# A change to a kernel

A Trainium2 kernel in raw Bass. Each change is traced through the code before it is run; then its result is given, and at the end why.

## The inputs

From the reference program:

~~~python
kernel_name = 'mk_conv_attn_hybrid_d4_conv_nhwc128_2ca581'
~~~

The reference program's inputs, by name, type and shape:

~~~text
x: float32 [4, 48, 48, 128]
L0_conv_in_proj_w: float32 [512, 128]
L0_conv_conv_w: float32 [256, 1, 3, 3]
L0_conv_conv_b: float32 [256]
L0_conv_x_proj_w: float32 [4, 40, 256]
L0_conv_dt_proj_w: float32 [4, 256, 8]
L0_conv_dt_proj_b: float32 [4, 256]
L0_conv_A_logs: float32 [1024, 16]
L0_conv_Ds: float32 [1024]
L0_conv_norm_g: float32 [256]
L0_conv_norm_b: float32 [256]
L0_conv_out_proj_w: float32 [128, 256]
L1_conv_kernel: float32 [3, 3, 128, 128]
L1_conv_bias: float32 [128]
L1_conv_offset_w: float32 [3, 3, 128, 18]
L1_conv_offset_b: float32 [18]
L2_attn_Wq: float32 [128, 128]
L2_attn_bq: float32 [128]
L2_attn_Wk: float32 [128, 128]
L2_attn_bk: float32 [128]
L2_attn_Wv: float32 [128, 128]
L2_attn_bv: float32 [128]
L2_attn_Wo: float32 [128, 128]
L2_attn_bo: float32 [128]
L2_ffn_router_w: float32 [128, 8]
L2_ffn_router_b: float32 [8]
L2_ffn_expert_w: float32 [8, 128, 128]
L2_ffn_expert_b: float32 [8, 128]
L3_attn_Wq: float32 [128, 128]
L3_attn_Wk: float32 [128, 128]
L3_attn_Wv: float32 [128, 128]
L3_ffn_sigma: float32 [16]
L3_ffn_phi: float32 [4096, 16]
L3_ffn_M_u: float32 [4, 3, 128, 128]
L3_ffn_M_phi_plus: float32 [4, 16, 128, 128]
L3_ffn_M_phi_minus: float32 [4, 16, 128, 128]
L3_ffn_log_weights: float32 [4]
L3_ffn_gumbel: float32 [4]
~~~

## The kernel

This version passes the check below. Parts that the changes do not touch are left out, as marked.

~~~python
from contextlib import ExitStack
import numpy as np
import concourse.bass as bass
from concourse import mybir
F32 = mybir.dt.float32
BF16 = mybir.dt.bfloat16
F16 = mybir.dt.float16
I32 = mybir.dt.int32
U32 = mybir.dt.uint32
ALU = mybir.AluOpType
ACT = mybir.ActivationFunctionType
AX = mybir.AxisListType
ds = bass.ds
P = 128
NB, HH, WW, C = 4, 48, 48, 128
L = HH * WW
NT = NB * L
BANK = 512
class Steps:
    def __init__(self, eng, sem, base=0):
        self.eng, self.sem, self.base, self.n = eng, sem, base, 0
    def mark(self, ins):
        ins.then_inc(self.sem, 1)
        self.n += 1
    def wait(self):
        self.eng.wait_ge(self.sem, self.base + self.n)
    def link(self, ins):
        self.mark(ins)
        self.wait()
class Semaphores:
    def __init__(self, nc, ctx, prefix):
        self.nc, self.ctx, self.prefix, self.made = nc, ctx, prefix, []
# ... lines 33 to 38 left out
            def _(pool):
                for s in self.made:
                    pool.sem_clear(s)
DI, NS, RK, KD = 256, 16, 8, 4
RC = 384
# ... lines 44 to 46 left out
LB = RC // P
# ... lines 48 to 55 left out
        def sb(name, shape, dt=F32):
            return ctx.enter_context(nc.sbuf_tensor("l0_" + name, shape, dt))
        sem = Semaphores(nc, ctx, "l0_")
        ps = w["psum"]
# ... lines 60 to 70 left out
        ident = sb("ident", [P, P])
# ... lines 72 to 95 left out
        low = cut(28920, 2 * RC).rearrange("p (r l) -> p r l", r=2)
# ... lines 97 to 100 left out
        xres = cut(6912, L)
        yacc = cut(9216, 2 * L).rearrange("p (h l) -> p h l", h=2)
        s_x, s_a, s_v, s_gm, s_px = (sem(n) for n in ("x_loaded", "act_step", "dve_step", "gn_mean", "xin_made"))
        s_cv, s_cs, s_tap, s_mz = (sem(n) for n in ("conv_made", "conv_summed", "tap_added", "pad_zeroed"))
# ... lines 105 to 113 left out
        s_xr, s_st, s_z, s_sg, s_gt, s_mn, s_ce, s_sq, s_vr, s_ln, s_rs, s_sc, s_gy, s_o, s_res = (sem(n) for n in (
            "x_again", "stored", "gate_proj", "gate_sigmoid", "gate_made", "mean", "centred", "squared", "var",
            "log_var", "rstd", "scaled", "gated", "out_made", "residual"))
# ... lines 117 to 125 left out
            def _(sp):
                sp.dma_start(gnx[:], x_in[:, 0:L]).then_inc(s_x, 16)
                for dst, src in loads:
                    sp.dma_start(dst, src).then_inc(s_w, 16)
            @block.gpsimd
            def _(pool):
                pool.memset(xpad[:], 0.0).then_inc(s_st, NRC * 16)
            @block.scalar
            def _(act):
                act.wait_ge(s_w, 16 * len(loads))
                act.activation(A[:], A[:], ACT.Exp).then_inc(s_wc, 1)
            @block.vector
            def _(dve):
                dve.wait_ge(s_w, 16 * len(loads))
                for h in range(2):
                    for t in range(NTE):
                        dve.tensor_scalar(diag[:, h, t, :], ident[:], conv_w[:, h, t:t + 1], None, ALU.mult)
                dve.tensor_reduce(Dsum[:], Dk[:].rearrange("p k h -> p h k"), AX.X, ALU.add)
                dve.memset(low[32:64], 1.0)
                dve.wait_ge(s_wc, 1)
                dve.tensor_scalar(A[:], A[:], -1.0, None, ALU.mult)
# ... lines 147 to 215 left out
                def _(pool):
                    pool.memset(xpad[:], 0.0).then_inc(s_mz, 1)
                    pool.wait_ge(s_st, (b + 1) * NRC * 16)
# ... lines 219 to 554 left out
                def _(sp):
                    sp.dma_start(xres, x_in[:, ds(b * L, L)]).then_inc(s_xr, 16)
                    sp.wait_ge(s_z, (b + 1) * NRC)
                    sp.dma_start(gnx[:], w["x_next"][:, ds(b * L, L)]).then_inc(s_x, 16)
                    for c in range(NRC):
                        col = sp.snap(b * L + c * RC)
                        sp.wait_ge(s_res, b * NRC + c + 1)
                        sp.dma_start(x_out[:, ds(col, RC)], xres[:, c * RC:(c + 1) * RC]).then_inc(s_st, 16)
# ... lines 563 to 676 left out
            def _(sp):
                sp.wait_ge(s_x, 16 * (NB + 1))
                sp.wait_ge(s_st, 16 * NRC * (NB + 1))
# ... lines 680 to 695 left out
        def sb(name, shape, dt=F32):
            return ctx.enter_context(nc.sbuf_tensor("l12_" + name, shape, dt))
        sem = Semaphores(nc, ctx, "l12_")
        ps = w["psum"]
        xres = w["stream"]
        ident = sb("ident", [P, P])
# ... lines 702 to 715 left out
        near, far, low = (sb(n, [P, TB, 2 * TAPS]) for n in ("near", "far", "low"))
        it = sb("it", [P, TB, 2 * TAPS], I32)
        idx = sb("idx", [P, 2, TB, TAPS], U32)
        val = sb("val", [P, 2, TAPS * P])
        xn = sb("xn", [P, 2, L])
        wq, wkv, bq, wo, bo = sb("wq", [P, C]), sb("wkv", [P, 2 * C]), sb("bq", [P, 1]), sb("wo", [P, C]), sb("bo", [P, 1])
        bias_kv, ones_c, heads, cmat = sb("bias_kv", [P, 2 * C]), sb("ones_c", [P, P]), sb("heads", [P, P]), sb("cmat", [P, P])
        sq, rs = sb("sq", [P, CW]), sb("rs", [P, CW])
        kk, kneg, phik = (sb(n, [P, 2, C]) for n in ("kk", "kneg", "phik"))
# ... lines 725 to 736 left out
        s_bank, s_wd, s_ev, s_out, s_res, s_wp = (sem(n) for n in (
            "sum_bank", "weighted", "summed_copied", "out_made", "residual", "weights_spread"))
        s_xs = [sem(f"rows_stored_{r}") for r in range(XR)]
        s_gat = [sem(f"gathered_{r}") for r in range(GB)]
        s_lp, s_ld, s_hp, s_hd, s_sq, s_ln, s_rs, s_kb, s_kn, s_ke, s_qn, s_qe, s_vs, s_mx, s_e, s_st, s_wc, s_dl, s_dr, s_cm = (sem(n) for n in (
            "round_laid", "round_taken", "half_laid", "half_weighted", "squared", "log_var", "rstd", "k_biased", "k_negative", "k_exp",
            "q_negative", "q_exp", "quotient_step", "logits_centred", "logits_exp", "choice_step", "mix_weights", "den_log", "den_inverse", "centring_made"))
# ... lines 744 to 755 left out
        def own(j, c):
            return xn[:, j % 2, c * CW:(c + 1) * CW]
# ... lines 758 to 1249 left out
def normalize(nc, ctx, sem, name, ps, src, dst, ones_c, eps, n=NCK, width=BANK):
    sq = ctx.enter_context(nc.sbuf_tensor(name + "_sq", [P, 2, width], F32))
    rs = ctx.enter_context(nc.sbuf_tensor(name + "_rs", [P, 3, width], F32))
# ... lines 1253 to 1274 left out
        def _(dve):
            for c in range(n + 2):
                if c < n:
                    dve.wait_ge(s_mean, c + 1)
                    dve.tensor_tensor(dst[:, cols(c)], src[:, cols(c)], bank(c % 2), ALU.subtract).then_inc(s_cent, 1)
                if c >= 2:
                    d = c - 2
                    dve.wait_ge(s_rs, d + 1)
                    dve.tensor_tensor(dst[:, cols(d)], dst[:, cols(d)], rs[:, d % 3, :], ALU.mult).then_inc(s_out, 1)
# ... lines 1284 to 1300 left out
def layer2_attention(nc, w, image):
    with ExitStack() as ctx:
        def sb(name, shape, dt=F32):
            return ctx.enter_context(nc.sbuf_tensor("la_" + name, shape, dt))
        sem = Semaphores(nc, ctx, "la_")
        ps = w["psum"]
        xres, xb = w["stream"][:, image * L:(image + 1) * L], sb("xb", [P, L])
        wq, wkv, bq, wo, bo = sb("wq", [P, C]), sb("wkv", [P, 2 * C]), sb("bq", [P, 1]), sb("wo", [P, C]), sb("bo", [P, 1])
        bkv, ones_r = sb("bkv", [1, 2 * C]), sb("ones_r", [1, P])
        ones_c, heads = sb("ones_c", [P, P]), sb("heads", [P, P])
# ... lines 1311 to 1315 left out
        kk, bias_kv = sb("kk", [P, 2, C]), sb("bias_kv", [P, 2 * C])
# ... lines 1317 to 1319 left out
        s_w, s_kv, s_kn, s_ke, s_pk, s_vv, s_acc, s_kvm = (sem(n) for n in (
            "loaded", "kv_made", "k_negative", "k_exp", "phi_k", "v_copied", "kv_summed", "kv_masked"))
        s_q, s_qn, s_qe, s_pq, s_dl, s_dr, s_nd, s_vn, s_o, s_res, s_kb, s_one, s_bs = (sem(n) for n in (
            "q_made", "q_negative", "q_exp", "phi_q", "den_log", "den_inverse", "numden", "normalized", "out", "residual", "k_biased", "ones", "bias_spread"))
        with nc.Block() as block:
            @block.sync
            def _(sp):
                for dst, src in loads:
                    sp.dma_start(dst, src).then_inc(s_w, 16)
            @block.vector
            def _(dve):
                dve.memset(vv[:], 1.0)
                dve.memset(ones_r[:], 1.0).then_inc(s_one, 1)
                dve.wait_ge(s_bs, 1)
                dve.tensor_copy(bias_kv[:], ps[:, 0:2 * C])
            @block.tensor
            def _(pe):
                pe.wait_ge(s_w, 16 * len(loads))
                pe.wait_ge(s_one, 1)
                pe.matmul(ps[:, 0:2 * C], ones_r[:], bkv[:], start=True, stop=True).then_inc(s_bs, 1)
# ... lines 1340 to 1444 left out
def layer2_experts(nc, w, images):
    with ExitStack() as ctx:
        def sb(name, shape, dt=F32):
            return ctx.enter_context(nc.sbuf_tensor("mo_" + name, shape, dt))
        sem = Semaphores(nc, ctx, "mo_")
        ps = w["psum"]
        NI, tiles = len(images), len(images) * TB
        xres, xn = w["stream"][:, images[0] * L:(images[-1] + 1) * L], sb("xn", [P, NI * L])
        rw, rb, rb_all, ones_r = sb("rw", [P, NE]), sb("rb", [1, NE]), sb("rb_all", [P, NE]), sb("ones_r", [1, P])
        ew, eb = sb("ew", [P, NE * C]), sb("eb", [NE, C])
        ones_c, ident, order = sb("ones_c", [P, P]), sb("ident", [P, P]), sb("order", [P, NE])
# ... lines 1456 to 1463 left out
        s_wt, s_wc, s_ex, s_mul, s_half, s_pr, s_o, s_res = (sem(n) for n in (
            "weights_turned", "weights_copied", "experts", "weighted", "halved", "quartered", "mixed", "residual"))
        with nc.Block() as block:
            @block.sync
            def _(sp):
                for dst, src in loads:
                    sp.dma_start(dst, src).then_inc(s_w, 16)
            @block.vector
            def _(dve):
                dve.memset(ones_r[:], 1.0).then_inc(s_one, 1)
                dve.wait_ge(s_bs, 1)
                dve.tensor_copy(rb_all[:], ps[:, 0:NE])
            @block.tensor
            def _(pe):
                pe.wait_ge(s_w, 16 * len(loads))
                pe.wait_ge(s_one, 1)
                pe.matmul(ps[:, 0:NE], ones_r[:], rb[:], start=True, stop=True).then_inc(s_bs, 1)
            @block.gpsimd
            def _(pool):
                pool.wait_ge(s_w, 16 * len(loads))
# ... lines 1484 to 1486 left out
            def _(dve):
                for b in range(NI):
                    dve.wait_ge(s_lg, b + 1)
                    dve.tensor_tensor(lg[:, b * TB:(b + 1) * TB, :], ps[:, BANK * b:BANK * b + TB * NE].rearrange("p (t e) -> p t e", e=NE),
                                      rb_all[:].unsqueeze(1).broadcast_to([P, TB, NE]), ALU.add).then_inc(s_lc, 1)
            @block.tensor
            def _(pe):
                for b in range(NI):
                    for t in range(TB):
                        n = b * TB + t
                        mm = pe.matmul(ps[:, BANK * b + t * NE:BANK * b + (t + 1) * NE], xn[:, n * P:(n + 1) * P], rw[:], start=True, stop=True)
                    mm.then_inc(s_lg, 1)
# ... lines 1499 to 1523 left out
            def _(act):
                act.wait_ge(s_v, 2)
                act.activation(lg[:], lg[:], ACT.Exp).then_inc(s_e, 1)
        with nc.Block() as block:
# ... lines 1528 to 1547 left out
            def _(pool):
                for t in range(tiles):
                    pool.wait_ge(s_mul, t + 1)
                    pool.tensor_tensor(ep[:, t % 3, 0:4], ep[:, t % 3, 0:4], ep[:, t % 3, 4:8], ALU.add).then_inc(s_half, 1)
            @block.scalar
            def _(act):
                for t in range(tiles):
                    act.wait_ge(s_wt, t + 1)
                    if t >= 4:
                        act.wait_ge(s_o, t - 3)
                    act.activation(wT[:, t % 4, :], ps[0:NE, BANK * (6 + t % 2):BANK * (6 + t % 2) + P], ACT.Copy).then_inc(s_wc, 1)
            @block.tensor
            def _(pe):
# ... lines 1561 to 1564 left out
                def mix(t):
                    pe.wait_ge(s_wc, t + 1)
                    pe.wait_ge(s_pr, t + 1)
                    if t >= 2:
                        pe.wait_ge(s_res, t - 1)
                    dst = ps[:, BANK * (4 + t % 2):BANK * (4 + t % 2) + P]
                    pe.matmul(dst, eb[:], wT[:, t % 4, :], start=True, stop=False)
                    for e in range(2):
                        mm = pe.matmul(dst, ep[:, t % 3, e, :], ident[:], start=False, stop=(e == 1))
                    mm.then_inc(s_o, 1)
# ... lines 1575 to 1586 left out
def layer3_attention(nc, w):
    with ExitStack() as ctx:
        def sb(name, shape, dt=F32):
            return ctx.enter_context(nc.sbuf_tensor("ca_" + name, shape, dt))
        sem = Semaphores(nc, ctx, "ca_")
        ps = w["psum"]
        xres, xn, xb = w["stream"], sb("xn", [P, NT]), sb("xb", [P, L])
        wq, wk, wv = sb("wq", [P, C]), sb("wk", [P, C]), sb("wv", [P, C])
        ones_c, ident, mask = sb("ones_c", [P, P]), sb("ident", [P, P]), sb("mask", [P, P])
        q, k, v = sb("q", [P, L]), sb("k", [P, L]), sb("v", [P, TB, C])
        S = sb("S", [P, 3, L])
# ... lines 1598 to 1603 stand in the diff
            "loaded", "x_copied", "projected", "proj_copied", "out_divided", "out_turned"))
        s_s, s_sc, s_nm, s_e, s_v, s_t, s_tc, s_o, s_res, s_fr = (sem(n) for n in (
            "scores", "scores_copied", "row_max", "exp", "dve", "turned", "turned_copied", "out", "residual", "rows_free"))
        with nc.Block() as block:
            @block.sync
            def _(sp):
                for dst, src in loads:
# ... lines 1611 to 1616 stand in the diff
        scale = 1.0 / float(np.sqrt(np.float32(C)))
        with nc.Fori(0, NB) as b:
            with nc.Block() as block:
                @block.vector
                def _(dve):
                    dve.tensor_copy(xb[:], xn[:, ds(b * L, L)]).then_inc(s_xb, 1)
# ... lines 1623 to 1638 left out
                def _(act):
                    for n in range(NPJ):
# ... lines 1641 to 1643 left out
                        if n < 2 * NRC:
                            act.activation((q, k)[n // NRC][:, c * RC:(c + 1) * RC], src, ACT.Copy).then_inc(s_pc, 1)
                        else:
                            tt = (n - 2 * NRC) * 3
                            act.activation(v[:, tt:tt + 3, :].rearrange("p t c -> p (t c)"), src, ACT.Copy).then_inc(s_pc, 1)
            chunks = [(i, o, min(BANK, (i + 1) * P - o)) for i in range(TB) for o in range(0, (i + 1) * P, BANK)]
# ... lines 1650 to 1655 stand in the diff
                        for g in range(first[i], first[i + 1]):
                            _, o, n = chunks[g]
# ... lines 1658 to 1760 left out
KF, KU = 16, 3
HL = L // 2
HB = HL // P
# ... lines 1764 to 1767 left out
def layer3_spectral(nc, w, f_scr, f_sum, out):
    with ExitStack() as ctx:
        def sb(name, shape, dt=F32):
            return ctx.enter_context(nc.sbuf_tensor("st_" + name, shape, dt))
        sem = Semaphores(nc, ctx, "st_")
        ps = w["psum"]
        xres, xn = w["stream"], sb("xn", [P, NT])
        ones_c, ident = sb("ones_c", [P, P]), sb("ident", [P, P])
        sg, lw, gu, order4 = sb("sg", [P, KF]), sb("lw", [P, 4]), sb("gu", [P, 4]), sb("order4", [P, 4])
        t4, u4, wt = sb("t4", [P, 4]), sb("u4", [P, 4]), sb("wt", [P, 4])
        t1, t1b = sb("t1", [P, 1]), sb("t1b", [P, 1])
        mu = sb("mu", [P, 4, KU, C])
        xp = sb("xp", [P, KU - 1 + L])
        xr = sb("xr", [P, 2, HL])
        NX = 2 * (HB + LB) + 2 * 3 * LB + 2
        xt = sb("xt", [P, 2, NX, C], F16)
        mab = sb("mab", [P, 2, 2, 4, C])
        F = sb("F", [P, 2, 2, 2, FW], F16)
# ... lines 1786 to 1793 stand in the diff
        parts_at = FS[0:NF].rearrange("p r o z g x -> p (r o z g x)")
        taps_h, taps_l = (parts_at[:, i * (P + HL):(i + 1) * (P + HL)] for i in range(2))
        sums = mab[0:NF].rearrange("p r a m c -> p (r a m c)")[:, 0:2 * SR].rearrange("p (g x) -> p g x", g=2)
        threes = xr[0:NF].rearrange("p q x -> p (q x)")[:, 0:4 * SETW].rearrange("p (g x) -> p g x", g=4)
        sets_h, sets_l = (parts_at[:, 2 * (P + HL) + i * SETS * SETW:2 * (P + HL) + (i + 1) * SETS * SETW]
                          .rearrange("p (g x) -> p g x", g=SETS) for i in range(2))
        xe_at = (mab[:].rearrange("p r a m c -> p (r a m c)"), Wm[:].rearrange("p r z m c -> p (r z m c)"))
        xe = [flat[:, 0:9 * C].rearrange("p (g e c) -> p g e c", g=3, e=3) for flat in xe_at]
        xf = [flat[:, 9 * C:10 * C] for flat in xe_at]
# ... lines 1803 to 1808 stand in the diff
                 (taps, w["phi"].rearrange("k z x -> (k z) x"))]
# ... lines 1810 to 1815 stand in the diff
                for dst, src in loads:
                    sp.dma_start(dst, src).then_inc(s_w, 16)
                sp.wait_ge(s_th, 2)
                sp.dma_start(f_scr[0], taps_h).then_inc(s_ts, 16)
                sp.dma_start(f_scr[1], taps_l).then_inc(s_ts, 16)
                sp.wait_ge(s_th, 6)
                sp.dma_start(f_sum[0], sets_h).then_inc(s_ts, 16)
                sp.dma_start(f_sum[1], sets_l).then_inc(s_ts, 16)
# ... lines 1824 to 1832 stand in the diff
            def _(dve):
                st = Steps(dve, s_v)
                dve.sem_inc(s_ed, 24)
# ... lines 1836 to 1845 left out
                st.link(dve.tensor_reduce(t1b[:], t4[:], AX.X, ALU.max))
                st.link(dve.tensor_scalar(u4[:], t4[:], t1b[:, 0:1], None, ALU.is_equal))
                st.link(dve.tensor_tensor(u4[:], u4[:], order4[:], ALU.mult))
                st.link(dve.tensor_reduce(t1b[:], u4[:], AX.X, ALU.max))
# ... lines 1850 to 1864 stand in the diff
                tap = taps[:, P:]
                st.mark(dve.tensor_copy(sums[:, 0, 0:RC], tap[:, 0:RC]))
                st.mark(dve.tensor_tensor(sums[:, 0, RC:SR], tap[:, 0:RC], tap[:, RC:SR], ALU.add))
                st.link(dve.tensor_tensor(sums[:, 1, :], tap[:, 0:SR], tap[:, RC:RC + SR], ALU.add))
                st.mark(dve.tensor_tensor(threes[:, 0], tap[:, 0:SETW], tap[:, P:P + SETW], ALU.add))
# ... lines 1870 to 1876 left out
                for at, n, of in ((0, 2, sums[:, :, P:P + SETW]), (2, 4, threes)):
                    dve.tensor_tensor(sets_l[:, at:at + n], of, sets_h[:, at:at + n], ALU.subtract).then_inc(s_th, 1)
                dve.wait_ge(s_tp, 1)
                dve.wait_ge(s_pw, 2)
# ... lines 1881 to 1888 stand in the diff
                act.activation(t4[:], lw[:], ACT.Exp).then_inc(s_e, 1)
                act.activation(sg[:], sg[:], ACT.Sqrt).then_inc(s_pw, 1)
# ... lines 1891 to 1899 stand in the diff
            return slice(at, min(at + LB, NX))
        def turned_of(n):
            return ps[:, BANK * (n % 8):BANK * (n % 8) + (RC if n < NXG - 1 else 2 * P)]
        s_fl, s_kd = ([sem(f"{n}_{r}") for r in range(2)] for n in ("filter_loaded", "filter_done"))
        s_ml, s_ad, s_wm = ([sem(f"{n}_{r}") for r in range(2)] for n in ("matrices_loaded", "matrices_added", "matrices_mixed"))
        s_mm = sem("mixing_step")
        s_cv, s_ea, s_res, s_st = (sem(n) for n in ("convolved", "copied_act", "residual", "stored"))
# ... lines 1907 to 1923 left out
        def totals(p, c):
            return [(m, lo, hi, place(p, lo)) for r0, r1 in rows_of(c) for m, lo, hi in pieces(r0, r1)]
        with nc.Fori(0, NB) as b:
# ... lines 1927 to 1974 left out
                def _(act):
                    for j in range(3):
                        act.activation(xp[:, KU - 1 + 2 * RC * j:KU - 1 + 2 * RC * (j + 1)], xn[:, ds(b * L + 2 * RC * j, 2 * RC)], ACT.Copy).then_inc(s_xp, 1)
                    for n in range(NXG):
                        act.wait_ge(s_tt, b * NXG + n + 1)
                        act.activation(xt[:, 0, blocks_of(n), :].rearrange("p n c -> p (n c)"), turned_of(n),
                                       ACT.Copy, scale=XS).then_inc(s_tc, 1)
            with nc.Block() as block:
# ... lines 1983 to 1985 left out
                def use(i, r):
                    return b * USES[r] + i
# ... lines 1988 to 2007 left out
                def _(pe):
# ... lines 2009 to 2011 left out
                    for p in range(2):
                        for c in range(3):
                            for t in range(KU):
                                for m, lo, hi, o in totals(p, c):
                                    src = xp[:, KU - 1 + p - t + 2 * lo:KU - 1 + p - t + 2 * hi - 1:2]
                                    pe.matmul(ps[:, o:o + hi - lo], mu[:, m, t, :], src, start=False, stop=False,
                                              skip_group_check=True)
# ... lines 2019 to 2022 left out
                    def triangle(u, x0, edge):
# ... lines 2024 to 2032 left out
                    def own(u, at, three, x0, start):
                        r, z, q, shift = shape(u)
                        for i in range(LB):
                            for m, (xpart, fpart) in enumerate(PARTS):
                                mm = pe.matmul(ps[:, at + i * P:at + (i + 1) * P], xt[:, xpart, x0 + LB - 1 - i, :],
                                               FS[:, r, fpart, z, three, shift + i * P:shift + (i + 1) * P],
                                               start=(start and i + m == 0), stop=(i == LB - 1 and m == 2), skip_group_check=True)
                        return mm
                    def pairs(u, tap, group, start):
                        r, z, q, shift = shape(u)
                        for e, d in enumerate((0, 2, 1)):
                            for m, (xpart, fpart) in enumerate(PARTS):
                                mm = pe.matmul(ps[:, PAIR + e * P:PAIR + (e + 1) * P], xt[:, xpart, PAIR0 + (3 * q + group) * 3 + e, :],
# ... lines 2046 to 2058 stand in the diff
                        pairs(u, F[:, :, :, :, 2 * P:], 2, True).then_inc(s_cv, 1)
                    def first(u):
                        triangle(u, u % 2 * HB, PAIR0 + 9 * (u % 2) + 1).then_inc(s_cv, 1)
                    def second(u, copied):
# ... lines 2063 to 2104 stand in the diff
                @block.vector
                def _(dve):
                    def mix_step(kk, i, r, step, total):
                        if step == 0:
                            dve.wait_ge(s_ml[r], use(i, r) * 32 + 32)
                            dve.wait_ge(s_kd[r], b * (KF // 2) + i)
                            dve.tensor_tensor(Wm[:, r, 0], mab[:, r, 0], mab[:, r, 1], ALU.add).then_inc(s_ad[r], 1)
                            dve.tensor_tensor(Wm[:, r, 1], mab[:, r, 0], mab[:, r, 1], ALU.subtract).then_inc(s_ad[r], 1)
                            return
                        m = step - 1
                        if m == 0:
                            dve.wait_ge(s_ad[r], use(i, r) * 2 + 2)
                        else:
                            dve.wait_ge(s_mm, total + 2 * m)
                        for z in range(2):
                            own, weight = Wm[:, r, z, m], mweight[:, ds(kk, 1), z, m:m + 1]
                            if m == 0:
                                ins = dve.tensor_scalar(own, own, weight, None, ALU.mult)
                            else:
                                ins = dve.scalar_tensor_tensor(own, own, weight, Wm[:, r, z, m - 1], ALU.mult, ALU.add)
                            ins.then_inc(s_mm, 1)
                        if m == 3:
                            dve.wait_ge(s_mm, total + 8)
                            dve.sem_inc(s_wm[r], 1)
                    base = b * (KF + 1) * 8
                    for step in range(5):
                        mix_step(0, 0, 0, step, base)
                    with dve.Fori(0, KF // 2) as i:
                        unit = (b * KF + i * 2) * NU
                        for u in range(2 * NU):
                            r, step = u // NU, u % NU * 2
                            at = (unit + u) * 12 + 24
                            second, third = Uc[:, 0, :], Uc[:, 1, :]
                            low_ps, edge_s = ps[:, LOW:LOW + BANK], low_s[:, RC:]
                            dve.wait_ge(s_ea, (unit + u) * 4 + 3)
                            dve.tensor_tensor(low_s[:, P:2 * P], low_s[:, P:2 * P], edge_s, ALU.add).then_inc(s_ed, 1)
# ... lines 2141 to 2161 stand in the diff
                            if step + 1 < 5:
                                mix_step(i * 2 + r + 1, i + r, 1 - r, step + 1, base + (i * 2 + r + 1) * 8)
                    for r in range(2):
                        dve.wait_ge(s_kd[r], (b + 1) * (KF // 2))
                    for p in range(2):
                        for lo, hi, src in ((0, RC, ps[:, 2 * p * BANK:2 * p * BANK + RC]),
                                            (RC, 2 * RC, ps[:, (2 * p + 1) * BANK:(2 * p + 1) * BANK + RC]),
                                            (2 * RC, 2 * RC + 2 * P, ps[:, 2 * p * BANK:2 * (p + 1) * BANK].rearrange("p (o x) -> p o x", o=2)[:, :, RC:]),
                                            (2 * RC + 2 * P, HL, ps[:, 4 * BANK + p * P:4 * BANK + (p + 1) * P])):
# ... lines 2171 to 2192 stand in the diff
                sp.wait_ge(s_st, NB * 16)
        sem.clear()
# ... lines 2195 to 2262 left out
def program(nc, w, x_in, out, scratch):
    with nc.sbuf_tensor("eps", [P, 2], F32) as eps, nc.semaphore("eps_loaded") as s_eps, \
# ... lines 2265 to 2267 left out
            def _(sp):
                sp.dma_start(eps[:], w["eps"]).then_inc(s_eps, 16)
                sp.wait_ge(s_eps, 16)
        def part(prefix):
            own = {k[len(prefix):]: v for k, v in w.items() if k.startswith(prefix)}
            return {**w, **own, "eps5": eps[:, 0:1], "psum": psum}
# ... lines 2274 to 2281 stand in the diff
            layer2_experts(nc, part("mo_"), (NB - 2, NB - 1))
            layer3_attention(nc, part("ca_"))
            f_sum = nc.dram_tensor("filter_sums", (2, KF * 2, SETS * SETW), F16, kind="Internal").ap()
            layer3_spectral(nc, part("st_"), f_scr, f_sum.rearrange("o k (g x) -> o k g x", g=SETS), out)
def kernel(**inputs):
# ... lines 2287 to 2298 left out
    scratch.append(nc.dram_tensor("padded_image", (NB, IW, IW, C), F32, kind="Internal").ap())
    scratch.append(nc.dram_tensor("neighbourhoods", (NB * QW * QW, 4 * C), F32, kind="Internal").ap())
    scratch.append(nc.dram_tensor("filter_parts", (2, KF * 2, P + HL), F16, kind="Internal").ap())
# ... lines 2302 to 2305 left out
~~~

## The check

Each version is built for the chip and then run in the instruction-level simulator with its race detector on. The run must end, and the outputs must be finite and agree with the reference within bounds. A version can fail by a data race, a semaphore race, a deadlock, NaN or inf, wrong values, a read of memory that it has not written, or a refusal by the build. The simulator fills memory that was never written with NaN and refuses most reads of bytes that still belong to an earlier tile.

## Change 1, to the kernel above

~~~diff
--- before.py
+++ after.py
@@ -1598,6 +1598,11 @@
         nmax, rsum, rinv = sb("nmax", [P, 2]), sb("rsum", [P, 2]), sb("rinv", [P, 2])
         PT = sb("PT", [P, 3, BANK])
         O = sb("O", [P, 2, C])
+        tile = sb("tile", [P, 2, 2, 4 * C])
+        power = sb("power", [P, 2 * 4 * C])
+        s_tl, s_pk = sem("matrices_loaded"), sem("peak_step")
+        NKB = KF // NB
+        TREE = 10
         loads = [(wq[:], w["wq"]), (wk[:], w["wk"]), (wv[:], w["wv"]), (ones_c[:], w["ones_c"]),
                  (ident[:], w["ident"]), (mask[:], w["mask"])]
         s_w, s_xb, s_pj, s_pc, s_od, s_ot = (sem(n) for n in (
@@ -1611,6 +1616,7 @@
                     sp.dma_start(dst, src).then_inc(s_w, 16)
             @block.gpsimd
             def _(pool):
+                pool.memset(power[:], 0.0)
                 pool.wait_ge(s_w, 16 * len(loads))
         normalize(nc, ctx, sem, "ca_ln", ps, xres, xn, ones_c[:], w["eps5"])
         NPJ = 2 * NRC + TB // 3
@@ -1650,6 +1656,27 @@
             first = [next(n for n, ch in enumerate(chunks) if ch[0] == i) for i in range(TB)] + [len(chunks)]
             NCHK = len(chunks)
             with nc.Block() as block:
+                @block.sync
+                def _(sp):
+                    for j in range(NKB):
+                        kk = sp.snap(b * NKB + j)
+                        if j >= 2:
+                            sp.wait_ge(s_pk, b * (2 * NKB + TREE) + 2 * (j - 1))
+                        for i, m in enumerate((w["st_mp"], w["st_mm"])):
+                            sp.dma_start(tile[:, j % 2, i], m[ds(kk, 1)].rearrange("o p m c -> p (o m c)")).then_inc(s_tl, 16)
+                @block.gpsimd
+                def _(pool):
+                    base = b * (2 * NKB + TREE)
+                    for j in range(NKB):
+                        own = tile[:, j % 2].rearrange("p i c -> p (i c)")
+                        pool.wait_ge(s_tl, b * NKB * 32 + 32 * (j + 1))
+                        pool.tensor_tensor(own, own, own, ALU.mult).then_inc(s_pk, 1)
+                        pool.wait_ge(s_pk, base + 2 * j + 1)
+                        pool.tensor_tensor(power[:], power[:], own, ALU.add).then_inc(s_pk, 1)
+                    for t in range(TREE):
+                        n = 2 * 4 * C >> t + 1
+                        pool.wait_ge(s_pk, base + 2 * NKB + t)
+                        pool.tensor_tensor(w["peak"][:, 0:1] if t == TREE - 1 else power[:, 0:n], power[:, 0:n], power[:, n:2 * n], ALU.add).then_inc(s_pk, 1)
                 @block.tensor
                 def _(pe):
                     def scores(i):
@@ -1786,8 +1813,8 @@
         FS = sb("FS", [P, 2, 2, 2, SETS, SW], F16)
         Wm = sb("Wm", [P, 2, 2, 4, C])
         Uc, low_s = sb("Uc", [P, 2, RC]), sb("low_s", [P, BANK])
-        own_s, pair_s = sb("own_s", [P, 2, RC]), sb("pair_s", [P, 2, RC])
-        pair_1, pair_2 = sb("pair_1", [P, RC]), sb("pair_2", [P, RC])
+        kept = xr[:].rearrange("p q x -> p (q x)")[:, 0:6 * RC].rearrange("p (n x) -> p n x", n=6)
+        own_s, pair_s, pair_1, pair_2 = kept[:, 0:2, :], kept[:, 2:4, :], kept[:, 4, :], kept[:, 5, :]
         nought = sb("nought", [P, BANK], BF16)
         NF = KF * 2
         taps, taps_abs = xp[0:NF, KU - 1:KU - 1 + P + HL], xr[0:NF].rearrange("p q x -> p (q x)")[:, 0:P + HL]
@@ -1803,6 +1830,8 @@
         xd = xe_at[0][:, 10 * C:10 * C + 2 * RC].rearrange("p (q x) -> p q x", q=2)
         top, top_inv, top_rep = sb("top", [NF, 1]), sb("top_inv", [NF, 1]), sb("top_rep", [NF, P])
         mscale = sb("mscale", [P, KF + 1, 2])
+        bound, bound_rep = sb("bound", [P, 2]), xn[:, 0:P]
+        grow, shrink = sb("grow", [P, 1]), sb("shrink", [P, 1])
         mweight = sb("mweight", [P, KF + 1, 2, 4])
         loads = [(ones_c[:], w["ones_c"]), (ident[:], w["ident"]), (sg[:], w["sigma"]), (lw[:], w["lw"]),
                  (gu[:], w["gumbel"]), (order4[:], w["order4"]), (mu[:], w["mu"]),
@@ -1810,6 +1839,9 @@
         s_w, s_v, s_e, s_pw, s_ta, s_th, s_tr, s_tp, s_ts = (sem(n) for n in (
             "loaded", "dve", "exp", "power", "taps_abs", "taps_parts", "tops_laid", "tops_spread", "taps_stored"))
         s_ed = sem("combined")
+        s_uh, s_ul, s_mx, s_wh = (sem(n) for n in ("outputs_high", "outputs_low", "outputs_mixed", "mixing_high"))
+        s_wl = [[sem(f"mixing_low_{z}_{r}") for r in range(2)] for z in range(2)]
+        s_bd = sem("bound_spread")
         with nc.Block() as block:
             @block.sync
             def _(sp):
@@ -1824,9 +1856,13 @@
                 sp.wait_ge(s_ts, 64)
             @block.gpsimd
             def _(pool):
+                pool.sem_inc(s_ul, 3)
                 pool.wait_ge(s_w, 16 * len(loads))
             @block.tensor
             def _(pe):
+                pe.sem_inc(s_mx, 3)
+                pe.wait_ge(s_bd, 1)
+                pe.matmul(ps[:, BANK:BANK + P], bound_rep, ident[:], start=True, stop=True).then_inc(s_bd, 1)
                 pe.wait_ge(s_tr, 1)
                 pe.matmul(ps[:, 0:NF], top_rep[:], ident[0:NF, 0:NF], start=True, stop=True).then_inc(s_tp, 1)
             @block.vector
@@ -1850,15 +1886,15 @@
                 st.link(dve.tensor_scalar(u4[:], u4[:], t1b[:, 0:1], None, ALU.is_equal))
                 st.link(dve.tensor_tensor(wt[:], u4[:], t4[:], ALU.subtract))
                 st.link(dve.tensor_tensor(wt[:], wt[:], t4[:], ALU.add))
-                st.link(dve.tensor_scalar(mu[:, 0], mu[:, 0], wt[:, 0:1], None, ALU.mult))
-                for m in range(1, 4):
-                    st.link(dve.scalar_tensor_tensor(mu[:, m], mu[:, m], wt[:, m:m + 1], mu[:, m - 1], ALU.mult, ALU.add))
+                dve.tensor_scalar(bound_rep, ones_c[:], w["peak"][:, 0:1], float(P), ALU.mult, ALU.mult).then_inc(s_bd, 1)
+                dve.wait_ge(s_bd, 2)
+                dve.tensor_reduce(bound[:, 0:1], ps[:, BANK:BANK + P], AX.X, ALU.max).then_inc(s_bd, 1)
                 dve.wait_ge(s_ta, 1)
                 st.link(dve.tensor_reduce(top[:], taps_abs, AX.X, ALU.max))
                 st.link(dve.tensor_scalar(top[:], top[:], 1e-30, None, ALU.max))
                 st.link(dve.reciprocal(top_inv[:], top[:]))
-                dve.tensor_scalar(top_rep[:], ones_c[0:NF, :], top[:, 0:1], 128.0 * 2.0 ** -23, ALU.mult, ALU.mult).then_inc(s_tr, 1)
-                st.link(dve.tensor_scalar(taps, taps, top_inv[:, 0:1], 2.0 ** 13, ALU.mult, ALU.mult))
+                dve.tensor_scalar(top_rep[:], ones_c[0:NF, :], top[:, 0:1], 128.0 / 4.0, ALU.mult, ALU.mult).then_inc(s_tr, 1)
+                st.link(dve.tensor_scalar(taps, taps, top_inv[:, 0:1], 2.0, ALU.mult, ALU.mult))
                 dve.tensor_copy(taps_h, taps).then_inc(s_th, 1)
                 dve.wait_ge(s_th, 1)
                 dve.tensor_tensor(taps_l, taps, taps_h, ALU.subtract).then_inc(s_th, 1)
@@ -1881,8 +1917,18 @@
                 st.link(dve.memset(mscale[:, KF:], 0.0))
                 st.link(dve.tensor_tensor(mscale[:, 0:KF], ps[:, 0:NF].rearrange("p (k z) -> p k z", z=2),
                                           sg[:].unsqueeze(2).broadcast_to([P, KF, 2]), ALU.mult))
+                dve.wait_ge(s_bd, 4)
+                st.link(dve.tensor_reduce(bound[:, 1:2], mscale[:].rearrange("p k z -> p (k z)"), AX.X, ALU.max))
+                st.link(dve.tensor_tensor(bound[:, 0:1], bound[:, 0:1], bound[:, 1:2], ALU.mult))
+                st.link(dve.tensor_scalar(bound[:, 0:1], bound[:, 0:1], 1e-20, 2.0 ** -13, ALU.max, ALU.mult))
+                st.link(dve.reciprocal(grow[:], bound[:, 0:1]))
+                st.mark(dve.reciprocal(shrink[:], grow[:]))
+                st.link(dve.tensor_scalar(wt[:], wt[:], grow[:, 0:1], None, ALU.mult))
                 for m in range(4):
                     dve.tensor_scalar(mweight[:, :, :, m:m + 1], mscale[:].unsqueeze(3), wt[:, m:m + 1], None, ALU.mult)
+                st.link(dve.tensor_scalar(mu[:, 0], mu[:, 0], wt[:, 0:1], None, ALU.mult))
+                for m in range(1, 4):
+                    st.link(dve.scalar_tensor_tensor(mu[:, m], mu[:, m], wt[:, m:m + 1], mu[:, m - 1], ALU.mult, ALU.add))
             @block.scalar
             def _(act):
                 act.wait_ge(s_v, 3)
@@ -1891,9 +1937,13 @@
                 act.wait_ge(s_pw, 1)
                 act.activation(sg[:], sg[:], ACT.Sqrt).then_inc(s_pw, 1)
                 act.activation(taps_abs, taps, ACT.Abs).then_inc(s_ta, 1)
-        normalize(nc, ctx, sem, "st_ln", ps, xres, xn, ones_c[:], w["eps5"])
+                act.wait_ge(s_bd, 3)
+                act.activation(bound[:, 0:1], bound[:, 0:1], ACT.Sqrt).then_inc(s_bd, 1)
+        with ExitStack() as passing:
+            normalize(nc, passing, sem, "st_ln", ps, xres, xn, ones_c[:], w["eps5"])
+        U16, W16 = sb("U16", [P, 3, 2, RC], F16), sb("W16", [P, 2, 2, 2, 4, C], F16)
         s_xp, s_xc, s_xd, s_tt, s_tc, s_tl = (sem(n) for n in ("x_copied", "x_ordered", "x_differences", "turned", "first_part", "second_part"))
-        XS = 2.0 ** 10
+        XS = 2.0
         NXG, PAIR0, EDGE0 = NX // 3 + 1, 2 * (HB + LB), NX - 2
         def blocks_of(n):
             at = n % 2 * HB + n // 2 * LB if n < 2 * LB else 3 * n
@@ -2046,13 +2096,18 @@
                                                tap[:, r, fpart, z, shift + d * P:shift + (d + 1) * P],
                                                start=(start and e + m == 0), stop=(e == 2 and m == 2), skip_group_check=True)
                         return mm
-                    def mix(u, c):
+                    def mix(i, u, c):
                         r, z, q, _ = shape(u)
-                        for m, lo, hi, o in totals(z ^ q, c):
-                            src = low_s if c == 0 else Uc[:, c - 1]
-                            mm = pe.matmul(ps[:, o:o + hi - lo], Wm[:, r, z, m, :], src[:, lo - c * RC:hi - c * RC],
-                                           start=False, stop=False, skip_group_check=True)
-                        return mm
+                        made = ((b * KF + i * 2) * NU + u) * 3 + c + 1
+                        if c == 0 and q == 0:
+                            pe.wait_ge(s_wl[z][r], b * USES[r if z == 0 else 1] + i + 1)
+                        for upart, wpart in ((0, 0), (0, 1), (1, 0)):
+                            if wpart == 0:
+                                pe.wait_ge((s_uh, s_ul)[upart], made + 3 * upart)
+                            for m, lo, hi, o in totals(z ^ q, c):
+                                mm = pe.matmul(ps[:, o:o + hi - lo], W16[:, r, wpart, z, m, :], U16[:, c, upart, lo - c * RC:hi - c * RC],
+                                               start=False, stop=False, skip_group_check=True)
+                        mm.then_inc(s_mx, 1)
                     def shared(u):
                         own(u, OWN, 2, 2 * HB + u % 2 * LB, True).then_inc(s_cv, 1)
                     def shared_pairs(u):
@@ -2063,42 +2118,44 @@
                         pe.wait_ge(s_ea, copied + 2)
                         own(u, OWN, 3, u % 2 * HB + LB, False)
                         pairs(u, FS[:, :, :, :, 0], 1, False).then_inc(s_cv, 1)
+                    def third(u, copied):
+                        pe.wait_ge(s_ea, copied + 3)
+                        triangle(u, u % 2 * HB + 2 * LB, EDGE0 + u % 2)
+                        own(u, LOW, 4, u % 2 * HB, False).then_inc(s_cv, 1)
                     pe.wait_ge(s_fl[0], (b * (KF // 2) + 1) * 64)
                     shared(0)
                     shared_pairs(0)
                     first(0)
                     second(0, b * KF * NU * 4)
+                    third(0, b * KF * NU * 4)
                     def filters_pair(i, last):
                         unit = (b * KF + i * 2) * NU
                         for u in range(2 * NU):
-                            r, q = u // NU, u % 2
+                            r = u // NU
                             done = (unit + u) * 12 + 24
                             copied = (unit + u) * 4
-                            pe.wait_ge(s_ea, copied + 3)
-                            triangle(u, q * HB + 2 * LB, EDGE0 + q)
-                            own(u, LOW, 4, q * HB, False).then_inc(s_cv, 1)
-                            if u % NU == 0:
-                                pe.wait_ge(s_wm[r], use(i, r) + 1)
-                            pe.wait_ge(s_ed, done + 2)
-                            mix(u, 0)
+                            v = (u + 1) % (2 * NU)
+                            more = not (last and v == 0)
                             pe.wait_ge(s_ea, copied + 4)
                             pairs(u, FS[:, :, :, :, 1], 0, True).then_inc(s_cv, 1)
-                            pe.wait_ge(s_ed, done + 5)
-                            mix(u, 1)
-                            v = (u + 1) % (2 * NU)
-                            if not (last and v == 0):
+                            mix(i, u, 0)
+                            if more:
                                 if v % NU == 0:
                                     pe.wait_ge(s_fl[v // NU], (b * (KF // 2) + i + (1 if v else 2)) * 64)
+                                pe.wait_ge(s_ed, done + 3)
                                 shared(v)
                                 pe.wait_ge(s_ed, done + 7)
                                 shared_pairs(v)
+                            mix(i, u, 1)
+                            if more:
                                 pe.wait_ge(s_ed, done + 9)
                                 first(v)
                                 second(v, copied + 4)
-                            pe.wait_ge(s_ed, done + 12)
-                            mm = mix(u, 2)
+                                third(v, copied + 4)
+                            mix(i, u, 2)
                             if u % NU == NU - 1:
-                                mm.then_inc(s_kd[r], 1)
+                                pe.wait_ge(s_mx, (unit + u) * 3 + 6)
+                                pe.sem_inc(s_kd[r], 1)
                     with pe.Fori(0, KF // 2 - 1) as i:
                         filters_pair(i, False)
                     filters_pair(KF // 2 - 1, True)
@@ -2141,21 +2198,22 @@
                             dve.tensor_tensor(low_s[:, 2 * P:RC], low_s[:, 2 * P:RC], edge_s, ALU.subtract).then_inc(s_ed, 1)
                             dve.wait_ge(s_cv, (unit + u) * 6 + 4)
                             dve.wait_ge(s_ea, (unit + u) * 4 + 4)
-                            dve.tensor_tensor(second, ps[:, OWN:OWN + RC], pair_1[:], ALU.add).then_inc(s_ed, 1)
+                            dve.tensor_tensor(second, ps[:, OWN:OWN + RC], pair_1, ALU.add).then_inc(s_ed, 1)
                             dve.wait_ge(s_ed, at + 3)
                             dve.tensor_tensor(second[:, P:], second[:, P:], pair_1[:, 0:2 * P], ALU.subtract).then_inc(s_ed, 1)
                             dve.tensor_tensor(second[:, 0:P], second[:, 0:P], pair_1[:, 2 * P:], ALU.subtract).then_inc(s_ed, 1)
-                            if step < 5:
-                                mix_step(i * 2 + r + 1, i + r, 1 - r, step, base + (i * 2 + r + 1) * 8)
                             dve.wait_ge(s_cv, (unit + u) * 6 + 5)
+                            dve.wait_ge(s_ul, (unit + u) * 3 + 3)
                             dve.tensor_tensor(third, low_ps[:, 0:RC], own_s[:, u % 2, :], ALU.subtract).then_inc(s_ed, 1)
                             dve.wait_ge(s_cv, (unit + u) * 6 + 6)
-                            dve.tensor_tensor(pair_2[:], ps[:, PAIR:PAIR + RC], pair_s[:, u % 2, :], ALU.subtract).then_inc(s_ed, 1)
+                            dve.tensor_tensor(pair_2, ps[:, PAIR:PAIR + RC], pair_s[:, u % 2, :], ALU.subtract).then_inc(s_ed, 1)
                             dve.wait_ge(s_ed, at + 6)
                             dve.tensor_tensor(third[:, P:2 * P], third[:, P:2 * P], low_ps[:, RC:], ALU.add).then_inc(s_ed, 1)
                             dve.tensor_tensor(third[:, 2 * P:], third[:, 2 * P:], low_ps[:, RC:], ALU.subtract).then_inc(s_ed, 1)
+                            if step < 5:
+                                mix_step(i * 2 + r + 1, i + r, 1 - r, step, base + (i * 2 + r + 1) * 8)
                             dve.wait_ge(s_ed, at + 9)
-                            dve.tensor_tensor(third, third, pair_2[:], ALU.add).then_inc(s_ed, 1)
+                            dve.tensor_tensor(third, third, pair_2, ALU.add).then_inc(s_ed, 1)
                             dve.wait_ge(s_ed, at + 10)
                             dve.tensor_tensor(third[:, P:], third[:, P:], pair_2[:, 0:2 * P], ALU.subtract).then_inc(s_ed, 1)
                             dve.tensor_tensor(third[:, 0:P], third[:, 0:P], pair_2[:, 2 * P:], ALU.subtract).then_inc(s_ed, 1)
@@ -2171,22 +2229,67 @@
                             xs = xres[:, ds(b * L + 2 * lo, 2 * (hi - lo))].rearrange("p (a q) -> p q a", q=2)[:, p, :]
                             if hi - lo == 2 * P:
                                 xs = xs.rearrange("p (o x) -> p o x", o=2)
-                            dve.tensor_tensor(xs, xs, src, ALU.add).then_inc(s_res, 1)
+                            dve.scalar_tensor_tensor(xs, src, shrink[:, 0:1], xs, ALU.mult, ALU.add).then_inc(s_res, 1)
                 @block.scalar
                 def _(act):
-                    with act.Fori(0, KF // 2) as i:
+                    def keep(unit, u):
+                        act.wait_ge(s_cv, (unit + u) * 6 + 1)
+                        act.wait_ge(s_ed, (unit + u) * 12 + 9)
+                        act.activation(own_s[:, u % 2, :], ps[:, OWN:OWN + RC], ACT.Copy).then_inc(s_ea, 1)
+                        act.wait_ge(s_cv, (unit + u) * 6 + 2)
+                        act.activation(pair_s[:, u % 2, :], ps[:, PAIR:PAIR + RC], ACT.Copy).then_inc(s_ea, 1)
+                        act.wait_ge(s_cv, (unit + u) * 6 + 3)
+                        act.activation(low_s[:], ps[:, LOW:LOW + BANK], ACT.Copy).then_inc(s_ea, 1)
+                    def high(unit, u, c, done):
+                        act.wait_ge(s_mx, (unit + u) * 3 + c + 1)
+                        act.wait_ge(s_ed, (unit + u) * 12 + 24 + done)
+                        act.activation(U16[:, c, 0, :], low_s[:, 0:RC] if c == 0 else Uc[:, c - 1, :], ACT.Copy).then_inc(s_uh, 1)
+                    def mixing_high(i, r, z):
+                        act.wait_ge(s_wm[r], use(i, r) + 1)
+                        act.activation(W16[:, r, 0, z], Wm[:, r, z], ACT.Copy).then_inc(s_wh, 1)
+                    def filters_pair(i, last):
                         unit = (b * KF + i * 2) * NU
                         for u in range(2 * NU):
-                            act.wait_ge(s_cv, (unit + u) * 6 + 1)
-                            act.wait_ge(s_ed, (unit + u) * 12 + 9)
-                            act.activation(own_s[:, u % 2, :], ps[:, OWN:OWN + RC], ACT.Copy).then_inc(s_ea, 1)
-                            act.wait_ge(s_cv, (unit + u) * 6 + 2)
-                            act.activation(pair_s[:, u % 2, :], ps[:, PAIR:PAIR + RC], ACT.Copy).then_inc(s_ea, 1)
-                            act.wait_ge(s_cv, (unit + u) * 6 + 3)
-                            act.activation(low_s[:], ps[:, LOW:LOW + BANK], ACT.Copy).then_inc(s_ea, 1)
+                            r = u // NU
                             act.wait_ge(s_cv, (unit + u) * 6 + 4)
                             act.wait_ge(s_ed, (unit + u) * 12 + 17)
-                            act.activation(pair_1[:], ps[:, PAIR:PAIR + RC], ACT.Copy).then_inc(s_ea, 1)
+                            act.activation(pair_1, ps[:, PAIR:PAIR + RC], ACT.Copy).then_inc(s_ea, 1)
+                            high(unit, u, 0, 2)
+                            high(unit, u, 1, 5)
+                            if u % NU == 0:
+                                mixing_high(i, r, 1)
+                            if u % NU == NU - 1:
+                                mixing_high(i + r, 1 - r, 0)
+                            if not (last and u == 2 * NU - 1):
+                                keep(unit, u + 1)
+                            high(unit, u, 2, 12)
+                    mixing_high(0, 0, 0)
+                    keep(b * KF * NU, 0)
+                    with act.Fori(0, KF // 2 - 1) as i:
+                        filters_pair(i, False)
+                    filters_pair(KF // 2 - 1, True)
+                @block.gpsimd
+                def _(pool):
+                    def low(unit, u, c):
+                        pool.wait_ge(s_uh, (unit + u) * 3 + c + 1)
+                        src = low_s[:, 0:RC] if c == 0 else Uc[:, c - 1, :]
+                        pool.tensor_tensor(U16[:, c, 1, :], src, U16[:, c, 0, :], ALU.subtract).then_inc(s_ul, 1)
+                    def mixing_low(made, r, z):
+                        pool.wait_ge(s_wh, made)
+                        pool.tensor_tensor(W16[:, r, 1, z], Wm[:, r, z], W16[:, r, 0, z], ALU.subtract).then_inc(s_wl[z][r], 1)
+                    each = 2 * KF + 1
+                    mixing_low(b * each + 1, 0, 0)
+                    with pool.Fori(0, KF // 2) as i:
+                        unit = (b * KF + i * 2) * NU
+                        for u in range(2 * NU):
+                            r = u // NU
+                            low(unit, u, 0)
+                            low(unit, u, 1)
+                            if u % NU == 0:
+                                mixing_low(b * each + (i * 2 + r) * 2 + 2, r, 1)
+                            if u % NU == NU - 1:
+                                mixing_low(b * each + (i * 2 + r) * 2 + 3, 1 - r, 0)
+                            low(unit, u, 2)
         with nc.Block() as block:
             @block.sync
             def _(sp):
@@ -2274,8 +2377,8 @@
         x1, _, _, f_scr = scratch
         c_rows = nc.dram_tensor("c_rows", (2, NS, RC), F32, kind="Internal").ap()
         layer0(nc, x_in, part("l0_"), x1, c_rows)
-        with nc.sbuf_tensor("stream", [P, NT], F32) as stream:
-            w["stream"] = stream
+        with nc.sbuf_tensor("stream", [P, NT], F32) as stream, nc.sbuf_tensor("peak", [P, 1], F32) as peak:
+            w["stream"], w["peak"] = stream, peak
             tables = [nc.dram_tensor(f"neighbours_{b}", (QW * QW, 4 * C), F32, kind="Internal").ap() for b in range(NB)]
             layers12(nc, x1, part("l1_"), part("la_"), part("mo_"), tables)
             layer2_attention(nc, part("la_"), NB - 1)
~~~

### Trace

1. Hunks in diff order.
- layer3_attention allocations: `tile` [P,2,2,512], `power` [P,1024], semaphores `s_tl`, `s_pk`, constants `NKB`=4, `TREE`=10.
- Setup block: gpsimd memset of `power`.
- Per-image block: sync loads `st_mp`/`st_mm` rows into `tile`; gpsimd squares, accumulates, and folds into `peak`.
- layer3_spectral allocations: `own_s`, `pair_s`, `pair_1`, `pair_2` become views of `xr`; `bound`, `bound_rep` (on `xn`), `grow`, `shrink`, `U16`, `W16`, and new semaphores.
- Setup: initial `s_ul`, `s_mx` of 3; the `s_bd` chain through PSUM bank 1; new scales 2.0 and 128/4; `mu` scaled later.
- `normalize` gets its own stack; `XS` becomes 2.
- PE: `mix` uses fp16 parts, `third` is added, the loop is reordered, and `s_kd` is raised by `sem_inc`.
- DVE: an `s_ul` wait, a moved `mix_step`, and `shrink` at the end.
- ACT: `keep`, `high`, `mixing_high`. Pool: `low`, `mixing_low`.
- program: `peak` [P,1] beside `stream`.

2. Name and life of `peak`. It is put in `w` before `part("ca_")` and `part("st_")` copy `w`, so both see one tensor. The last fold, t=9, has n = 1024 >> 10 = 1 and writes `w["peak"][:, 0:1]` from `power` columns 0 and 1. It is read by DVE in a later block. The write precedes the read across the blocks.

3. Does repeated folding of `power` give a wrong bound? The fold leaves copies in place, so images 1 to 3 count some terms again. The sum can only grow, and every term is a square. `peak` scales weights by `grow`, and `shrink` = 1/`grow` undoes it. A looser bound only lowers the fp16 magnitude, so no value is wrong from this.

4. Pool ordering through `s_pk`. Per image there are 8 + 10 = 18 increments, matching `2 * NKB + TREE`. For j=0 the square makes base+1, the wait is base+1, and the add makes base+2. For j=3 the wait is base+7 and the add makes base+8. Tree t=0 waits base+8, and t=9 waits base+17. Each read has its producer waited for. Sync at j=2 waits base+2, which is the square and add of slot 0, so slot reuse is covered.

5. Loading through `s_tl`. The writer is `sp.dma_start(tile[:, j % 2, i], ...).then_inc(s_tl, 16)`, two DMAs per j. The only gate is `if j >= 2`. At b=0:
- j=0: two DMAs into slot 0, worth 32.
- j=1: two DMAs into slot 1, worth 32, issued with no wait after j=0.
- pool at j=0: `pool.wait_ge(s_tl, b * NKB * 32 + 32 * (j + 1))`, that is 32.

Question: does 32 mean that slot 0 has landed? Four DMAs that add to one semaphore can be in flight, with 64 reachable. The Trainium skill's page on DMA bandwidth and descriptors says each participating engine posts its own +1, the engines finish independently, and two DMAs in flight on one semaphore let the later one's early completions fill the earlier one's count. So 32 can be met by 20 from j=0 and 12 from j=1. The page also says that one queue gives no completion order.

6. Could another line close it? Nothing on sync waits for j=0 before issuing j=1. `s_pk` gates only j=2 and 3. A middle trip: j=2 is issued after base+2, when j=1's loads may still be in flight, and the pool waits 64 while up to 96 can be added; the doubt repeats. Only the last trip, 128 at b=0, equals the whole total. At b=1 the threshold is 160 and the same overlap of j=0 and j=1 exists. Within one j the two DMAs are safe, since their sum is awaited; the fault is across slots. By contrast the matrices of the spectral part use `s_ml[r]`, one semaphore per slot. This place does not close.

7. `s_bd` chain: `bound_rep` makes 1, the PE matmul 2, the DVE reduce 3, ACT Sqrt 4. Each consumer waits for exactly its predecessor, so this closes. Its matmul writes bank 1 and the tops matmul writes bank 0.

8. `kept` size: 6*384 = 2304 columns equals 2*HL = 2*1152, so it fits `xr` exactly. `xr` users in the left-out lines cannot be followed.

9. Initial offsets in the convolution, with U the unit count. `high` waits `s_mx` >= 3U+c+1 with a start of 3, so it needs the mix of unit U-1, part c, before rewriting `U16[:, c, 0]`. DVE waits `s_ul` >= 3U+3, so the pool has read `Uc[:, 1]` of unit U-1. PE waits `s_ul` at made+3, which is its own part. These agree for U=0, 1 and the last.

10. `low_s` overwrite by `keep`: it waits for the next unit's third `s_cv`, raised by `first(v)`. PE issues that after `mix(i, u, 0)` and `mix(i, u, 1)`, which waited for the pool's `s_ul`. Old readers of `low_s` and `Uc[:, 0]` are finished.

11. PSUM in the new PE order. DVE's step 3 reads OWN, and PE waits done+3 before `shared(v)`. Step 7 reads PAIR, with done+7 before `shared_pairs(v)`. Step 9 reads LOW, with done+9 before `first(v)`. The ACT copies are covered by the `s_ea` waits in `second`, `third` and the loop top.

12. Weights. `s_wh` gets 1 + 16*2 = 33 per image, equal to `each`; the last pool wait is b*33 + 15*2 + 3 = 33 at b=0. With NU=4, `Wm` is rewritten only after `s_kd`, which PE raises after `s_mx` reaches (unit+u)*3+6, all mixes of the filter. A cycle was sought: ACT's `keep(v)` needs `first(v)`, which needs only parts 0 and 1 of unit u, already made by ACT before `keep`. No cycle appears.

13. Magnitude: the bound covers row norms, so eight terms give at most about sqrt(8)*8192 = 23170, below the fp16 limit. No infinity is seen.

14. Weighing. The convolution rewrite closes on its waits. The one open place is `s_tl`: the wait for 32 can be met by increments of different DMAs from the first image onward. It is a shared-count wait and so a semaphore race before the stale read of `tile` that it would permit. A semaphore race at the attention part's matrix loads is expected to be met first.

Verdict before the run: it fails with a semaphore race (chance of passing: 7 in 100).

### Result

The version failed with a semaphore race.

~~~text
SemaphoreRace: Pool (I-29453) waits for semaphore $154 ca_matrices_loaded >= 32, which can be met by SP (I-29410) (incremented it to 16), SP (I-29411) (incremented it to 32) and also by SP (I-29418) (incremented it to 48), SP (I-29419) (incremented it to 64): on hardware the wait may pass after either.
~~~

## Trying a fix

Steps 5 and 6 found it: Pool's wait for `ca_matrices_loaded >= 32` counts SP I-29410 and I-29411, slot 0, while I-29418 and I-29419, slot 1, can add too. The repair can give each slot of `tile` its own count, keeping both loads in flight.

~~~diff
--- before.py
+++ after.py
@@ -1601,5 +1601,5 @@
         tile = sb("tile", [P, 2, 2, 4 * C])
         power = sb("power", [P, 2 * 4 * C])
-        s_tl, s_pk = sem("matrices_loaded"), sem("peak_step")
+        s_tl, s_pk = [sem(f"matrices_loaded_{r}") for r in range(2)], sem("peak_step")
         NKB = KF // NB
         TREE = 10
@@ -1664,5 +1664,5 @@
                             sp.wait_ge(s_pk, b * (2 * NKB + TREE) + 2 * (j - 1))
                         for i, m in enumerate((w["st_mp"], w["st_mm"])):
-                            sp.dma_start(tile[:, j % 2, i], m[ds(kk, 1)].rearrange("o p m c -> p (o m c)")).then_inc(s_tl, 16)
+                            sp.dma_start(tile[:, j % 2, i], m[ds(kk, 1)].rearrange("o p m c -> p (o m c)")).then_inc(s_tl[j % 2], 16)
                 @block.gpsimd
                 def _(pool):
@@ -1670,5 +1670,5 @@
                     for j in range(NKB):
                         own = tile[:, j % 2].rearrange("p i c -> p (i c)")
-                        pool.wait_ge(s_tl, b * NKB * 32 + 32 * (j + 1))
+                        pool.wait_ge(s_tl[j % 2], b * NKB * 16 + 32 * (j // 2 + 1))
                         pool.tensor_tensor(own, own, own, ALU.mult).then_inc(s_pk, 1)
                         pool.wait_ge(s_pk, base + 2 * j + 1)
~~~

Each slot gets two loads of 32 per image, so 64, which is `NKB * 16`; Pool waits for 32 and then 64 on it. The slot's next load is issued only after `s_pk` shows its square and add done, which follow the wait. One more semaphore is needed. The remaining risk is a fault in the spectral part, whose waits close on the printed lines but whose run this race stopped short of; left-out readers of `xr` count there. Chance of passing: 83 in 100.

The patched version passed the check.

The pass confirms the cause, and it shows no fault left in the spectral part for these inputs; the patched version was not run on a chip. The patch cures the fault: both slots' loads still overlap, at the cost of one semaphore. The forecast's "The slot's next load is issued only after `s_pk`" holds within an image only: `if j >= 2:` skips each image's first loads, which rest on the block's end.

## Why change 1 failed

The rule comes from the Trainium skill's page on DMA bandwidth and descriptors, as step 5 applies it: below the whole total of the DMAs in flight, a count that they share does not tell which of them has landed. Nothing protected these loads before, since the change added them.

A run on a chip could go wrong: the pool could square bytes of slot 0 that have not landed, and `peak` would then rest on stale data. No run shows that read.

The trace in hindsight. The verdict before the run was right. Step 5 decided it, with the wait for 32 against 64 reachable. Step 6 is right in "Only the last trip, 128 at b=0, equals the whole total". The loads of j=3 need base+4, made by the add of j=1 before the pool's wait for 96, so 128 can be reached there. Step 8 left other `xr` users open and steps 9 to 12 rested partly on unprinted lines; the patched version keeps them all, so its pass settles them for the simulator.

To carry over. When a change lets several DMAs add to one semaphore, count for each wait every DMA that can be issued before that wait has passed. If the reachable total exceeds the threshold, each increment that the wait does not count must be ordered after the wait or after the increments that it counts, or go to another semaphore; one semaphore per slot does the last and keeps the loads of both slots in flight.
